# A change to a kernel

A Trainium2 kernel in raw Bass. Each change is traced through the code before it is run; then its result is given, and at the end why.

## The kernel

This version passes the check below. Parts that the changes do not touch are left out, as marked.

~~~python
import concourse.bass as bass
from concourse import mybir
from contextlib import ExitStack
FP32 = mybir.dt.float32
BF16 = mybir.dt.bfloat16
ALU = mybir.AluOpType
ACT = mybir.ActivationFunctionType
AX = mybir.AxisListType
P = 128
BATCH, CH, H = 128, 32, 512
PH = 4
Q = H // PH
TB = P // CH
TILES = BATCH // TB
KATT = 8
EXPERTS = 3
RANK = 40
GROUPS, TAPS = 4, 9
GC = CH // GROUPS
SLOTS = TAPS + 2 * (PH - 1)
HID = 1376
HK = (HID + P - 1) // P
HL = HID - (HK - 1) * P
CHUNKS = [(0, 464), (464, 464), (928, 448)]
NC = len(CHUNKS)
CW = 464
EGROUPS = [(0, 4), (4, 8), (8, HK)]
EPS = 1e-5
MAGIC = 12582912.0
U1, U2 = 4, 2
STAGE0 = 21
def build(nc, x, condT, w0, b0, w1c, b1, w2c, b2, kw, bias_k, wbT, b_base, enc, coefs, masks, fT,
          convw, cwT, fside, fw1, fw3, fw2, out):
    ctx = ExitStack()
    with ctx:
        def sb(name, shape, dt):
            return ctx.enter_context(nc.sbuf_tensor(name, shape, dt))
        def sem(name):
            return ctx.enter_context(nc.semaphore(name))
        x1_all = sb("x1_all", [P, TILES, H], FP32)
        zq_all = sb("zq_all", [P, TILES, PH, P], BF16)
        up_q = [sb(f"up_q{n}", [P, PH, HID], BF16) for n in range(2)]
        down_q = sb("down_q", [P, HK, H], BF16)
        step = sb("step", [P, TILES], FP32)
        ident = sb("ident", [P, P], FP32)
        wsum = sb("wsum", [P, 3, 2], FP32)
        wtot = sb("wtot", [P, 3, 2], FP32)
        wmean = sb("wmean", [P, 3], FP32)
        whalf = sb("whalf", [P, 2, 3], FP32)
        REGION = 10240
        region = sb("region", [P, REGION], FP32)
        used = [0]
        def cut(n):
            used[0] += n
            assert used[0] <= REGION, used[0]
            return region[:, used[0] - n:used[0]]
        mixw = cut(TILES * P).rearrange("p (t c) -> p t c", t=TILES)
# ... lines 58 to 61 left out
        used[0] = 0
        gate = cut(2 * HID).rearrange("p (s n) -> p s n", s=2)
        g = cut(2 * HID).rearrange("p (s n) -> p s n", s=2)
        gq = cut(2 * HID).rearrange("p (s n) -> p s n", s=2)
        hT = cut(HK * P).bitcast(BF16).rearrange("p (s k c) -> p s k c", s=2, k=HK)
        used[0] = used1
        yT = [sb(f"yT{s}", [P, PH, P], FP32) for s in range(2)]
# ... lines 69 to 76 left out
        neg = sb("neg", [P, HID], BF16)
        ft_sb = x1_all[:, 0:4, :]
        wb_sb = x1_all[:, 4:8, :]
        cf_sb = x1_all[:, 8, 0:EXPERTS * PH * RANK].rearrange("p (e n) -> p e n", e=EXPERTS)
        mcf = x1_all[:, 9, 0:EXPERTS * PH * RANK].rearrange("p (e n) -> p e n", e=EXPERTS)
        cfs = x1_all[:, 10, 0:2 * PH * RANK].rearrange("p (a n) -> p a n", a=2)
        mk_sb = x1_all[:, 11, 0:EXPERTS * PH * RANK // 4].bitcast(mybir.dt.uint8).rearrange("p (e n) -> p e n", e=EXPERTS)
        cond_sb = x1_all[:, 12, 0:BATCH]
        w0_sb = x1_all[:, 12, 128:256]
        w1c_sb = x1_all[:, 12, 256:384]
        h1_sb = x1_all[:, 13, 0:128]
        h2_sb = x1_all[:, 13, 128:256]
        w2c_sb = x1_all[:, 13, 256:264]
        cw_sb = x1_all[:, 13, 264:296]
        b0_sb = x1_all[:, 13, 296:297]
        b1_sb = x1_all[:, 13, 297:298]
        nmax = x1_all[:, 13, 298:299]
        esum = x1_all[:, 13, 299:300]
        einv = x1_all[:, 13, 300:301]
        e_sb = x1_all[:, 13, 304:312]
        att = x1_all[:, 13, 312:320]
        b2_sb = x1_all[0:1, 13, 320:328]
        fs_sb = x1_all[0:1, 13, 328:360]
        ones1 = x1_all[0:1, 13, 384:512]
        enc_sb = x1_all[0:RANK, 14, :]
        g_sb = x1_all[0:RANK, 15, :]
        attT = x1_all[0:KATT, 16, 0:BATCH]
        bk_sb = x1_all[0:KATT, 16, 128:160]
        cbv = x1_all[:, 16, 192:256]
        cbr = x1_all[:, 16, 256:384].rearrange("p (a n) -> p a n", a=2)
        cbs = x1_all[:, 16, 384:480].bitcast(BF16).rearrange("p (k a n) -> p k a n", k=3, a=2)
        kwr = zq_all[0:KATT, 8:24, :, :].rearrange("p t r c -> p (t r c)").bitcast(FP32).rearrange(
            "p (o j i) -> p o j i", o=CH, j=TB)
        bb_sb = x1_all[0:1, 17, :]
        bbr = x1_all[0:1, 18:20, :]
        bbs = x1_all[0:1, 20, :].bitcast(BF16)[:, 0:H]
        bbs2 = x1_all[0:1, 20, :].bitcast(BF16)[:, H:2 * H]
        bbs3 = x1_all[0:1, 19, :].bitcast(BF16)
        bb3 = sb("bb3", [P, H], BF16)
        sel = sb("sel", [P, 2, P], BF16)
        stage = x1_all[:, STAGE0:TILES, :].rearrange("p t n -> p (t n)")[:, 0:PH * HID]
        stage2 = x1_all[:, STAGE0:TILES, :].rearrange("p t n -> p (t n)")[:, 0:HK * H]
        ps = ctx.enter_context(nc.psum_tensor("ps", [P, 8, 512], FP32))
        ld_cond = sem("ld_cond")
        ld_fold = sem("ld_fold")
        ld_wb = sem("ld_wb")
        ld_bb = sem("ld_bb")
        ld_conv = sem("ld_conv")
        ld_rows = sem("ld_rows")
        zeroed = sem("zeroed")
# ... lines 127 to 129 left out
        attT_mm, aggb_mm, aggw_mm = sem("attT_mm"), sem("aggb_mm"), sem("aggw_mm")
        nmax_done, att_done, attT_done, cb_done = sem("nmax_done"), sem("att_done"), sem("attT_done"), sem("cb_done")
        bb_done, cfs_done, g_mm, g_ev = sem("bb_done"), sem("cfs_done"), sem("g_mm"), sem("g_ev")
        weff_mm, weff_ev, mix_ev, ctx_ev = sem("weff_mm"), sem("weff_ev"), sem("mix_ev"), sem("ctx_ev")
        ld_w = sem("ld_w")
        w_abs = sem("w_abs")
        pool0 = sem("pool0")
        w_free = sem("w_free")
        x_loaded = [sem(f"x_loaded{s}") for s in range(U1)]
        shuffled = [sem(f"shuffled{s}") for s in range(2)]
        yT_mm, yT_ev = sem("yT_mm"), sem("yT_ev")
        x1_mm, x1_done = sem("x1_mm"), sem("x1_done")
        z_mm, zmax_done, zmaxT_mm = sem("z_mm"), sem("zmax_done"), sem("zmaxT_mm")
        mraw_done, step_done, scale_done = sem("mraw_done"), sem("step_done"), sem("scale_done")
        srep_mm, srep_done, zs_done, zq_done = sem("srep_mm"), sem("srep_done"), sem("zs_done"), sem("zq_done")
        steps_kept = sem("steps_kept")
        deq_done, rowdeq_done = sem("deq_done"), sem("rowdeq_done")
        up_mm, gate_done, g_done = sem("up_mm"), sem("gate_done"), sem("g_done")
        gmax_done, gstep_done, gscale_done, gdeq_done = sem("gmax_done"), sem("gstep_done"), sem("gscale_done"), sem("gdeq_done")
        gq_done, hT_mm, hT_done = sem("gq_done"), sem("hT_mm"), sem("hT_done")
        down_mm, y_done, stored = sem("down_mm"), sem("y_done"), sem("stored")
        deq = sb("deq", [P, TILES, 2], FP32)
        rowdeq = sb("rowdeq", [P, 2, 2], FP32)
        gst = sb("gst", [P, 2, 4], FP32)
        def mix_copy(copy, half, j):
            src = ps[32 * j:32 * j + 32, 4 * half:4 * half + 4, :].rearrange(
                "p k (o t j) -> p (k o) t j", t=TILES, j=TB)[:, :, :, j]
            dst = mixw[32 * j:32 * j + 32, :, j * CH + 16 * half:j * CH + 16 * half + 16].rearrange("p t o -> p o t")
            return copy(dst, src)
        block = ctx.enter_context(nc.Block())
        @block.sync
        def _(sp):
            for dst, src in ((cond_sb, condT), (w0_sb, w0), (b0_sb, b0), (w1c_sb, w1c), (b1_sb, b1),
                             (w2c_sb, w2c), (b2_sb, b2), (cw_sb, cwT), (fs_sb, fside), (bk_sb, bias_k)):
                sp.dma_start(dst, src).then_inc(ld_cond, 16)
            for j in range(TB):
                sp.dma_start(kwr[:, :, j, :], kw).then_inc(ld_cond, 16)
            sp.dma_start(bb_sb, b_base).then_inc(ld_bb, 16)
            for t in range(U1):
                sp.dma_start(xs[:, t], x[t]).then_inc(x_loaded[t], 16)
            sp.wait_ge(zeroed, 1)
            sp.wait_ge(bb_done, 1)
            for k, part in enumerate((bbs, bbs2, bbs3[:, 0:H])):
                sp.dma_start(bb3[k:k + 1, :], part).then_inc(ld_rows, 16)
            sp.wait_ge(cb_done, 1)
            for a in range(2):
                for k in range(3):
                    sp.dma_start(rows6[3 * a + k:3 * a + k + 1, :].rearrange("p (b o) -> p b o", b=BATCH),
                                 cbs[:, k, a, :]).then_inc(ld_rows, 16)
            def shuffle(k, u):
                d = 2 + u
                s, tile = d % 2, 4 * k + d
                sp.wait_ge(x1_done, tile + 1)
                for b in range(TB):
                    sp.dma_start(x1p[s][:, b, 1:Q + 1],
                                 x1_all[b * CH:(b + 1) * CH, tile, :]).then_inc(shuffled[s], 16)
                if not (isinstance(k, int) and tile + U1 >= TILES):
                    sp.dma_start(xs[:, d % U1], x[tile + U1]).then_inc(x_loaded[d % U1], 16)
            shuffle(0, -2)
            shuffle(0, -1)
            with sp.Fori(0, 6) as k:
                for u in range(U1):
                    shuffle(k, u)
            for u in range(6):
                shuffle(6, u)
            with sp.Fori(0, TILES) as t:
                sp.wait_ge(y_done, t + 1)
                sp.dma_start(out[t], x1_all[:, t, :]).then_inc(stored, 16)
            sp.wait_ge(stored, 16 * TILES)
        @block.gpsimd
        def _(pool):
            n = [0]
            def link(ins):
                n[0] += 1
                ins.then_inc(pool0, 1)
                pool.wait_ge(pool0, n[0])
            nc.gpsimd.memset(bb3[:], 0.0)
            link(nc.gpsimd.memset(rows6, 0.0))
            nc.gpsimd.memset(ones1, 1.0)
            nc.gpsimd.memset(sel[:], 0.0).then_inc(pool0, 1)
            n[0] += 1
            nc.gpsimd.memset(ident[:], 0.0).then_inc(pool0, 1)
            n[0] += 1
            pool.wait_ge(pool0, n[0])
            nc.gpsimd.memset(sel[0:3, 0, :], 1.0)
            link(nc.gpsimd.memset(sel[0:6, 1, :], 1.0))
            nc.gpsimd.memset(sel[0:3, 1, :], 0.0)
            link(nc.gpsimd.affine_select(out=ident[:], in_=ident[:], compare_op=ALU.not_equal, fill=1.0,
                                         base=0, pattern=[[-1, P]], channel_multiplier=1))
            link(nc.gpsimd.memset(toep[:], 0.0))
            nc.gpsimd.memset(mixw, 0.0)
            nc.gpsimd.memset(x1p[0][:], 0.0)
            nc.gpsimd.memset(x1p[1][:], 0.0)
            link(nc.gpsimd.memset(wsum[:], 0.0))
            nc.gpsimd.nop().then_inc(zeroed, 1)
            for w in range(3):
                pool.wait_ge(w_abs, 2 * (w + 1))
                link(nc.gpsimd.partition_all_reduce(wtot[:, w, :], wsum[:, w, :], P, bass.bass_isa.ReduceOp.add))
                link(nc.gpsimd.tensor_tensor(wmean[:, w:w + 1], wtot[:, w, 0:1], wtot[:, w, 1:2], ALU.add))
                link(nc.gpsimd.tensor_scalar(wmean[:, w:w + 1], wmean[:, w:w + 1], 1.0 / (H * HID), EPS,
                                             ALU.mult, ALU.max))
                link(nc.gpsimd.tensor_scalar(whalf[:, 0, w:w + 1], wmean[:, w:w + 1], 0.5, None, ALU.mult))
                link(nc.gpsimd.tensor_scalar(whalf[:, 1, w:w + 1], wmean[:, w:w + 1], -0.5, None, ALU.mult))
                if w < 2:
                    parts = [(P, stage[:, r * HID:(r + 1) * HID], up_q[w][:, r, :], HID) for r in range(PH)]
                else:
                    parts = [(P, stage2[:, 2 * c * H:2 * (c + 1) * H],
                              down_q[:, 2 * c:2 * c + 2, :].rearrange("p k n -> p (k n)"), 2 * H)
                             for c in range((HK - 1) // 2)]
                    parts.append((HL, stage2[0:HL, (HK - 1) * H:HK * H], down_q[0:HL, HK - 1, :], H))
                for rows, src, dst, width in parts:
                    link(nc.gpsimd.tensor_scalar(neg[0:rows, 0:width], src, whalf[0:rows, 1, w:w + 1], None, ALU.is_lt))
                    link(nc.gpsimd.tensor_scalar(dst, src, whalf[0:rows, 0, w:w + 1], None, ALU.is_gt))
                    last = nc.gpsimd.tensor_tensor(dst, dst, neg[0:rows, 0:width], ALU.subtract)
                    link(last)
                nc.gpsimd.nop().then_inc(w_free, 1)
        @block.scalar
        def _(act):
            act.dma_start(cf_sb, coefs).then_inc(ld_fold, 16)
            act.dma_start(mk_sb, masks).then_inc(ld_fold, 16)
            act.dma_start(ft_sb, fT).then_inc(ld_fold, 16)
            act.dma_start(enc_sb, enc).then_inc(ld_fold, 16)
            act.dma_start(wb_sb, wbT).then_inc(ld_wb, 16)
            act.wait_ge(ld_cond, 16 * 14)
            act.wait_ge(h1_mm, 1)
            nc.scalar.activation(h1_sb, ps[:, 6, 0:BATCH], ACT.Gelu, bias=b0_sb).then_inc(h1_act, 1)
            act.wait_ge(h2_mm, 1)
            nc.scalar.activation(h2_sb, ps[:, 6, 128:256], ACT.Gelu, bias=b1_sb).then_inc(h2_act, 1)
            act.wait_ge(zeroed, 1)
            for r in range(PH):
                for gr in range(GROUPS):
                    p0 = gr * GC * PH + r
                    act.dma_start(toep[p0:p0 + (GC - 1) * PH + 1:PH, PH - 1 + r:PH - 1 + r + TAPS, gr * GC:(gr + 1) * GC],
                                  convw[gr]).then_inc(ld_conv, 16)
            act.wait_ge(nmax_done, 1)
            nc.scalar.activation(e_sb, ps[:, 7, 0:KATT], ACT.Exp, bias=nmax, accum_out=esum).then_inc(exp_act, 1)
            for half in range(2):
                act.wait_ge(aggw_mm, half + 1)
                for j in (2, 3):
                    mix_copy(nc.scalar.copy, half, j).then_inc(mix_ev, 1)
            for w, src in enumerate((fw1, fw3, fw2)):
                if w:
                    act.wait_ge(w_free, w)
                if w < 2:
                    for r in range(PH):
                        act.dma_start(stage[:, r * HID:(r + 1) * HID], src[:, r, :]).then_inc(ld_w, 16)
                    act.wait_ge(ld_w, 16 * PH * (w + 1))
                    nc.scalar.activation(up_q[w][:].rearrange("p r n -> p (r n)"), stage, ACT.Abs,
                                         accum_out=wsum[:, w, 0:1]).then_inc(w_abs, 2)
                else:
                    full = (HK - 1) * P
                    act.dma_start(stage2[:, 0:(HK - 1) * H].rearrange("p (k n) -> p k n", n=H),
                                  src[0:full, :].rearrange("(k p) n -> p k n", p=P)).then_inc(ld_w, 16)
                    act.dma_start(stage2[0:HL, (HK - 1) * H:HK * H], src[full:HID, :]).then_inc(ld_w, 16)
                    act.wait_ge(ld_w, 16 * (2 * PH + 2))
                    nc.scalar.activation(down_q[:, 0:HK - 1, :].rearrange("p k n -> p (k n)"),
                                         stage2[:, 0:(HK - 1) * H], ACT.Abs, accum_out=wsum[:, 2, 0:1]).then_inc(w_abs, 1)
                    nc.scalar.activation(down_q[0:HL, HK - 1, :], stage2[0:HL, (HK - 1) * H:HK * H], ACT.Abs,
                                         accum_out=wsum[0:HL, 2, 1:2]).then_inc(w_abs, 1)
            def silu(k, u, c):
                t = 2 * k + u
                c0, width = CHUNKS[c]
                bank = 2 * ((NC * u + c) % 2)
                act.wait_ge(up_mm, NC * t + c + 1)
                if c == 0:
                    act.wait_ge(rowdeq_done, t + 1)
                nc.scalar.activation(gate[:, u, c0:c0 + width], ps[:, bank, 0:width], ACT.Silu,
                                     scale=rowdeq[:, u, 0:1]).then_inc(gate_done, 1)
            def evacuate(k, u):
                t = 2 * k + u
                s = u % 2
                for e, (k0, k1) in enumerate(EGROUPS):
                    act.wait_ge(hT_mm, NC * t + e + 1)
                    if e == 0 and not (isinstance(k, int) and t < 2):
                        act.wait_ge(down_mm, t - 1)
                    rows = [(P, k0, k1)] if k1 < HK else [(P, k0, k1 - 1), (HL, k1 - 1, k1)]
                    for p, a, b in rows:
                        ins = nc.scalar.activation(
                            hT[0:p, s, a:b, :].rearrange("p k c -> p (k c)"),
                            ps[0:p, 4 + e, (a - k0) * P:(b - k0) * P], ACT.Copy, bias=-MAGIC)
                    ins.then_inc(hT_done, 1)
            def act_step(k, u, first=False):
                silu(k, u, 0)
                silu(k, u, 1)
                if not first:
                    evacuate(*((k, 0) if u else (k - 1, 1)))
                silu(k, u, 2)
# ... lines 317 to 323 left out
        def _(dve):
            n = [0]
            def link(ins):
                n[0] += 1
                ins.then_inc(dve0, 1)
                dve.wait_ge(dve0, n[0])
            V = nc.vector
            dve.wait_ge(ld_bb, 16)
            link(V.tensor_copy(bbs, bb_sb))
            link(V.tensor_tensor(bbr[:, 0, :], bb_sb, bbs, ALU.subtract))
            link(V.tensor_copy(bbs2, bbr[:, 0, :]))
            link(V.tensor_tensor(bbr[:, 0, :], bbr[:, 0, :], bbs2, ALU.subtract))
            V.tensor_copy(bbs3[:, 0:H], bbr[:, 0, :]).then_inc(bb_done, 1)
            dve.wait_ge(ld_fold, 64)
            link(V.tensor_tensor(mcf, cf_sb, mk_sb, ALU.mult))
# ... lines 339 to 359 left out
            link(V.tensor_tensor(cbr[:, :, CH:2 * CH], cbr[:, :, 0:CH], cbs[:, 1], ALU.subtract))
            V.tensor_copy(cbs[:, 2], cbr[:, :, CH:2 * CH]).then_inc(cb_done, 1)
            dve.wait_ge(zeroed, 1)
            for half in range(2):
                dve.wait_ge(aggw_mm, half + 1)
                for j in (0, 1):
                    mix_copy(V.tensor_copy, half, j).then_inc(mix_ev, 1)
            dve.wait_ge(ld_rows, 16 * 9)
            def absmax_z(k, d):
                t = 4 * k + d
                dve.wait_ge(z_mm, t + 1)
                V.tensor_reduce(zmax[:].rearrange("p (b c) -> p b c", b=TB),
                                ps[:, 4 + d % 2, :].rearrange("p (b r c) -> p b c r", b=TB, r=PH),
                                AX.X, ALU.max, apply_absolute_value=True).then_inc(zmax_done, 1)
            def row_scale(k, d):
                t = 4 * k + d
                dve.wait_ge(zmaxT_mm, t + 1)
                V.tensor_reduce(mraw[:], ps[:, 6 + d % 2, 0:P], AX.X, ALU.max).then_inc(mraw_done, 1)
                dve.wait_ge(mraw_done, t + 1)
                V.tensor_scalar(step1[:], mraw[:], EPS, 1.0 / 127.0, ALU.max, ALU.mult).then_inc(step_done, 1)
                dve.wait_ge(step_done, t + 1)
                V.reciprocal(scale[:, d % 2:d % 2 + 1], step1[:]).then_inc(scale_done, 1)
                V.tensor_copy(step[:, bass.ds(t, 1)], step1[:]).then_inc(steps_kept, 1)
            def add_residual(k, d):
                t = 4 * k + d
                dve.wait_ge(x1_mm, t + 1)
                V.tensor_tensor(x1_all[:, t, :], ps[:, 2 + d % 2, :],
                                xs[:, d % U1].rearrange("p r q -> p (r q)"), ALU.add).then_inc(x1_done, 1)
            def evac_y(k, d):
                t = 4 * k + d
                dve.wait_ge(yT_mm, t + 1)
                V.tensor_copy(yT[d % 2][:].rearrange("p r c -> p (r c)"), ps[:, d % 2, :]).then_inc(yT_ev, 1)
# ... lines 392 to 431 left out
            def row_factors(k, u):
                t = 2 * k + u
                V.tensor_copy(rowdeq[:, u, :], deq[:, t, :]).then_inc(rowdeq_done, 1)
            def gated(k, u, c):
                t = 2 * k + u
                c0, width = CHUNKS[c]
                bank = 2 * ((NC * u + c) % 2) + 1
                if c == 0:
                    dve.wait_ge(rowdeq_done, t + 1)
                dve.wait_ge(gate_done, NC * t + c + 1)
                if c == 0 and not (isinstance(k, int) and t < 2):
                    dve.wait_ge(gq_done, t - 1)
                V.scalar_tensor_tensor(g[:, u, c0:c0 + width], ps[:, bank, 0:width], rowdeq[:, u, 1:2],
                                       gate[:, u, c0:c0 + width], ALU.mult, ALU.mult).then_inc(g_done, 1)
            def quantise_g(k, u):
                t = 2 * k + u
                dve.wait_ge(g_done, NC * (t + 1))
                V.tensor_reduce(gst[:, u, 0:1], g[:, u, :], AX.X, ALU.max, apply_absolute_value=True).then_inc(gmax_done, 1)
                dve.wait_ge(gmax_done, t + 1)
                V.tensor_scalar(gst[:, u, 1:2], gst[:, u, 0:1], EPS, 1.0 / 127.0, ALU.max, ALU.mult).then_inc(gstep_done, 1)
                dve.wait_ge(gstep_done, t + 1)
                V.reciprocal(gst[:, u, 2:3], gst[:, u, 1:2]).then_inc(gscale_done, 1)
                dve.wait_ge(gscale_done, t + 1)
                if not (isinstance(k, int) and t < 2):
                    dve.wait_ge(hT_mm, NC * (t - 1))
                V.tensor_scalar(gq[:, u, :], g[:, u, :], gst[:, u, 2:3], MAGIC, ALU.mult, ALU.add).then_inc(gq_done, 1)
                V.tensor_scalar(gst[:, u, 3:4], gst[:, u, 1:2], wmean[:, 2:3], None, ALU.mult).then_inc(gdeq_done, 1)
            def finish(k, u):
                t = 2 * k + u
                dve.wait_ge(down_mm, t + 1)
                dve.wait_ge(gdeq_done, t + 1)
                V.scalar_tensor_tensor(x1_all[:, t, :], ps[:, 7, :], gst[:, u, 3:4], x1_all[:, t, :],
                                       ALU.mult, ALU.add).then_inc(y_done, 1)
            def dve_step2(k, u, first=False, last=False):
                for c in range(NC):
                    gated(k, u, c)
                if not last:
                    row_factors(*((k + 1, 0) if u else (k, 1)))
                quantise_g(k, u)
                if not first:
                    finish(*((k, 0) if u else (k - 1, 1)))
# ... lines 473 to 481 left out
        @block.tensor
        def _(pe):
            mm = nc.tensor.matmul
            pe.wait_ge(ld_cond, 16 * 14)
            mm(ps[:, 6, 0:BATCH], w0_sb, cond_sb, start=True, stop=True).then_inc(h1_mm, 1)
            pe.wait_ge(zeroed, 1)
            mm(ps[:, 5, CH:2 * CH], cond_sb, cw_sb, start=True, stop=False)
            mm(ps[:, 5, CH:2 * CH], ones1, fs_sb, start=False, stop=True).then_inc(ctx_mm, 1)
            pe.wait_ge(h1_act, 1)
            mm(ps[:, 6, 128:256], w1c_sb, h1_sb, start=True, stop=True).then_inc(h2_mm, 1)
            pe.wait_ge(cfs_done, 1)
            pe.wait_ge(ld_fold, 64)
# ... lines 494 to 501 left out
            for r in range(PH):
                mm(ps[:, r, :], enc_sb[:, r * Q:(r + 1) * Q], g_sb, start=True, stop=True).then_inc(weff_mm, 1)
            pe.wait_ge(att_done, 1)
            nc.tensor.transpose(ps[0:KATT, 7, 128:256], att, ident[:]).then_inc(attT_mm, 1)
            pe.wait_ge(attT_done, 1)
            mm(ps[:, 5, 0:CH], attT, bk_sb, start=True, stop=True).then_inc(aggb_mm, 1)
            pe.wait_ge(weff_ev, PH)
            pe.wait_ge(cb_done, 1)
            for o in range(CH):
                last = mm(ps[:, o // 4, (o % 4) * BATCH:(o % 4 + 1) * BATCH],
                          kwr[:, o].rearrange("p j i -> p (j i)"), attT, start=True, stop=True)
                if o % 16 == 15:
                    last.then_inc(aggw_mm, 1)
            pe.wait_ge(mix_ev, 8)
            pe.wait_ge(ld_rows, 16 * 9)
            pe.wait_ge(ld_conv, 16 * PH * GROUPS)
            def mix(k, d):
                t = 4 * k + d
                o = ps[:, d % 2, :]
                pe.wait_ge(x_loaded[d % U1], 16 * (k + d // U1 + 1))
                if not (isinstance(k, int) and t < 2):
                    pe.wait_ge(yT_ev, t - 1)
                rows = rows6[:, bass.ds(t * P, P)].rearrange("p (one c) -> p one c", one=1).to_broadcast([P, PH, P])
                mm(o, sel[:, 0, :], rows, start=True, stop=False)
                for r in range(PH):
                    last = mm(o[:, r * P:(r + 1) * P], xs[:, d % U1, r, :], mixw[:, t, :],
                              start=False, stop=(r == PH - 1))
                last.then_inc(yT_mm, 1)
# ... lines 530 to 553 left out
            def transpose_max(k, d):
                t = 4 * k + d
                pe.wait_ge(zmax_done, t + 1)
                nc.tensor.transpose(ps[:, 6 + d % 2, 0:P], zmax[:], ident[:]).then_inc(zmaxT_mm, 1)
            def spread_scale(k, d):
                t = 4 * k + d
                pe.wait_ge(scale_done, t + 1)
                nc.tensor.transpose(ps[:, 6 + d % 2, 128:256], scale[:, d % 2:d % 2 + 1].to_broadcast([P, P]),
                                    ident[:]).then_inc(srep_mm, 1)
# ... lines 563 to 596 left out
            def transpose_g(k, u):
                t = 2 * k + u
                pe.wait_ge(gq_done, t + 1)
                for e, (k0, k1) in enumerate(EGROUPS):
                    if not (isinstance(k, int) and t < 1):
                        pe.wait_ge(hT_done, NC * (t - 1) + e + 1)
                    for c in range(k0, k1):
                        w = P if c < HK - 1 else HL
                        last = nc.tensor.transpose(ps[0:w, 4 + e, (c - k0) * P:(c - k0 + 1) * P],
                                                   gq[:, u, c * P:c * P + w], ident[:])
                    last.then_inc(hT_mm, 1)
            def down(k, u):
                t = 2 * k + u
                if not (isinstance(k, int) and t < 1):
                    pe.wait_ge(y_done, t)
                for e, (k0, k1) in enumerate(EGROUPS):
                    pe.wait_ge(hT_done, NC * t + e + 1)
                    for c in range(k0, k1):
                        w = P if c < HK - 1 else HL
                        last = mm(ps[:, 7, :], hT[0:w, u, c, :], down_q[0:w, c, :],
                                  start=(c == 0), stop=(c == HK - 1))
                last.then_inc(down_mm, 1)
            def pe_step2(k, u, first=False):
                before = (k, 0) if u else (k - 1, 1)
                up(k, u, 0)
                up(k, u, 1)
                if not first:
                    transpose_g(*before)
                up(k, u, 2)
                if not first:
                    down(*before)
# ... lines 628 to 634 left out
def fourier():
    import numpy as np
    n = np.arange(H)
    f = np.zeros((H, H))
    f[0] = np.sqrt(H) / H
    for k in range(1, (H - 1) // 2 + 1):
        angle = 2 * np.pi * ((k * n) % H) / H
        f[2 * k - 1] = np.sqrt(H / 2.0) * 2 / H * np.cos(angle)
        f[2 * k] = np.sqrt(H / 2.0) * 2 / H * np.sin(angle)
    f[H - 1] = np.sqrt(H) / H * np.where(n % 2, -1.0, 1.0)
    return (f * 0.5).astype(np.float32)
def kernel(**inputs):
# ... lines 647 to 650 left out
    def phase(m):
        return m.reshape(m.shape[:-1] + (Q, PH)).swapaxes(-1, -2).reshape(m.shape)
    def chunked(m):
        return m.reshape(-1, P, m.shape[-1]).transpose(1, 0, 2)
    def per_expert(c0, c1):
        c = np.concatenate([c0, c1], axis=-1)
        return c.reshape(EXPERTS, PH, P, RANK).transpose(2, 0, 1, 3).reshape(P, EXPERTS, PH * RANK)
    arrays = {
        "x": phase(a["x"]).reshape(TILES, P, PH, Q),
        "condT": a["cond_128"].T,
        "w0": a["L0_cond_W0"], "b0": a["L0_cond_b0"].reshape(P, 1),
        "w1c": a["L0_cond_W1"], "b1": a["L0_cond_b1"].reshape(P, 1),
        "w2c": a["L0_cond_W2"], "b2": a["L0_cond_b2"].reshape(1, KATT),
        "kw": a["L0_cond_weight"].reshape(KATT, CH, CH), "bias_k": a["L0_cond_bias_k"],
        "wbT": chunked(phase(phase(a["L0_ffn_W_base"]).T)),
        "b_base": phase(a["L0_ffn_b_base"]).reshape(1, H),
        "enc": phase(np.concatenate([a["L0_ffn_enc0"], a["L0_ffn_enc1"]])),
        "coefs": per_expert(a["L0_ffn_coefs0"], a["L0_ffn_coefs1"]),
        "masks": per_expert(a["L0_ffn_mask0"], a["L0_ffn_mask1"]),
        "fT": chunked(phase(fourier())),
        "convw": a["L1_cond_weight"].reshape(GROUPS, GC, GC, TAPS)[..., ::-1].transpose(0, 2, 3, 1),
        "cwT": a["L1_cond_c_weight"].T, "fside": a["fside_S_0"].reshape(1, CH),
        "fw1": a["L1_ffn_w1"].T.reshape(Q, PH, HID), "fw3": a["L1_ffn_w3"].T.reshape(Q, PH, HID),
        "fw2": phase(a["L1_ffn_w2"].T),
    }
    nc = bacc.Bacc("TRN2", target_bir_lowering=False, num_devices=1)
    feeds, args = {}, []
    for name, m in arrays.items():
        feeds["in_" + name] = np.ascontiguousarray(m)
        args.append(nc.dram_tensor("in_" + name, m.shape, mybir.dt.from_np(m.dtype), kind="ExternalInput").ap())
    args.append(nc.dram_tensor("out", (TILES, P, H), FP32, kind="ExternalOutput").ap())
# ... lines 682 to 686 left out
~~~

## The check

Each version is built for the chip and then run in the instruction-level simulator with its race detector on. The run must end, and the outputs must be finite and agree with the reference within bounds. A version can fail by a data race, a semaphore race, a deadlock, NaN or inf, wrong values, a read of memory that it has not written, or a refusal by the build. The simulator fills memory that was never written with NaN and refuses most reads of bytes that still belong to an earlier tile.

## Change 1, to the kernel above

~~~diff
--- before.py
+++ after.py
@@ -25,12 +25,13 @@
 NC = len(CHUNKS)
 CW = 464
 EGROUPS = [(0, 4), (4, 8), (8, HK)]
+COND_OPS = 3 * P + KATT + CH + 2
+COND_ROWS = H + CH + KATT
 EPS = 1e-5
 MAGIC = 12582912.0
 U1, U2 = 4, 2
 STAGE0 = 21
-def build(nc, x, condT, w0, b0, w1c, b1, w2c, b2, kw, bias_k, wbT, b_base, enc, coefs, masks, fT,
-          convw, cwT, fside, fw1, fw3, fw2, out):
+def build(nc, x, cond_ops, cond_rows, expert_ops, wbT, enc, coefs, masks, fT, convw, fw1, fw3, fw2, out):
     ctx = ExitStack()
     with ctx:
         def sb(name, shape, dt):
@@ -43,6 +44,7 @@
         down_q = sb("down_q", [P, HK, H], BF16)
         step = sb("step", [P, TILES], FP32)
         ident = sb("ident", [P, P], FP32)
+        identb = sb("identb", [P, P], BF16)
         wsum = sb("wsum", [P, 3, 2], FP32)
         wtot = sb("wtot", [P, 3, 2], FP32)
         wmean = sb("wmean", [P, 3], FP32)
@@ -62,7 +64,8 @@
         used[0] = 0
         gate = cut(2 * HID).rearrange("p (s n) -> p s n", s=2)
         g = cut(2 * HID).rearrange("p (s n) -> p s n", s=2)
-        gq = cut(2 * HID).rearrange("p (s n) -> p s n", s=2)
+        gmag = cut(HID)
+        gq = cut(HID).bitcast(BF16).rearrange("p (s n) -> p s n", s=2)
         hT = cut(HK * P).bitcast(BF16).rearrange("p (s k c) -> p s k c", s=2, k=HK)
         used[0] = used1
         yT = [sb(f"yT{s}", [P, PH, P], FP32) for s in range(2)]
@@ -77,50 +80,50 @@
         neg = sb("neg", [P, HID], BF16)
         ft_sb = x1_all[:, 0:4, :]
         wb_sb = x1_all[:, 4:8, :]
-        cf_sb = x1_all[:, 8, 0:EXPERTS * PH * RANK].rearrange("p (e n) -> p e n", e=EXPERTS)
-        mcf = x1_all[:, 9, 0:EXPERTS * PH * RANK].rearrange("p (e n) -> p e n", e=EXPERTS)
+        cf_sb = x1_all[:, 9, 0:EXPERTS * PH * RANK].rearrange("p (e n) -> p e n", e=EXPERTS)
+        mcf = x1_all[:, 8, 0:EXPERTS * PH * RANK].rearrange("p (e n) -> p e n", e=EXPERTS)
         cfs = x1_all[:, 10, 0:2 * PH * RANK].rearrange("p (a n) -> p a n", a=2)
-        mk_sb = x1_all[:, 11, 0:EXPERTS * PH * RANK // 4].bitcast(mybir.dt.uint8).rearrange("p (e n) -> p e n", e=EXPERTS)
-        cond_sb = x1_all[:, 12, 0:BATCH]
-        w0_sb = x1_all[:, 12, 128:256]
-        w1c_sb = x1_all[:, 12, 256:384]
+        mk_sb = x1_all[:, 14, 0:EXPERTS * PH * RANK // 4].bitcast(mybir.dt.uint8).rearrange("p (e n) -> p e n", e=EXPERTS)
+        co_sb = x1_all[:, 12, 0:COND_OPS]
+        cond_sb, w0_sb, w1c_sb = (co_sb[:, n * P:(n + 1) * P] for n in range(3))
+        w2c_sb = co_sb[:, 3 * P:3 * P + KATT]
+        cw_sb = co_sb[:, 3 * P + KATT:3 * P + KATT + CH]
+        b0_sb = co_sb[:, COND_OPS - 2:COND_OPS - 1]
+        b1_sb = co_sb[:, COND_OPS - 1:COND_OPS]
         h1_sb = x1_all[:, 13, 0:128]
         h2_sb = x1_all[:, 13, 128:256]
-        w2c_sb = x1_all[:, 13, 256:264]
-        cw_sb = x1_all[:, 13, 264:296]
-        b0_sb = x1_all[:, 13, 296:297]
-        b1_sb = x1_all[:, 13, 297:298]
         nmax = x1_all[:, 13, 298:299]
         esum = x1_all[:, 13, 299:300]
         einv = x1_all[:, 13, 300:301]
         e_sb = x1_all[:, 13, 304:312]
         att = x1_all[:, 13, 312:320]
-        b2_sb = x1_all[0:1, 13, 320:328]
-        fs_sb = x1_all[0:1, 13, 328:360]
         ones1 = x1_all[0:1, 13, 384:512]
-        enc_sb = x1_all[0:RANK, 14, :]
-        g_sb = x1_all[0:RANK, 15, :]
+        cr_sb = x1_all[0:1, 17:19, :].rearrange("p a n -> p (a n)")[:, 0:COND_ROWS]
+        bb_sb, fs_sb, b2_sb = cr_sb[:, 0:H], cr_sb[:, H:H + CH], cr_sb[:, H + CH:COND_ROWS]
+        enc_sb = x1_all[0:RANK, 18, :]
+        g_sb = x1_all[0:RANK, 11, :]
         attT = x1_all[0:KATT, 16, 0:BATCH]
-        bk_sb = x1_all[0:KATT, 16, 128:160]
+        eo_sb = zq_all[0:KATT, 8:13, :, :].rearrange("p t r c -> p (t r c)").bitcast(FP32)[:, 0:CH * CH + CH]
+        kw_sb = eo_sb[:, 0:CH * CH].rearrange("p (o one i) -> p o one i", o=CH, one=1)
+        bk_sb = eo_sb[:, CH * CH:CH * CH + CH]
         cbv = x1_all[:, 16, 192:256]
         cbr = x1_all[:, 16, 256:384].rearrange("p (a n) -> p a n", a=2)
         cbs = x1_all[:, 16, 384:480].bitcast(BF16).rearrange("p (k a n) -> p k a n", k=3, a=2)
-        kwr = zq_all[0:KATT, 8:24, :, :].rearrange("p t r c -> p (t r c)").bitcast(FP32).rearrange(
-            "p (o j i) -> p o j i", o=CH, j=TB)
-        bb_sb = x1_all[0:1, 17, :]
-        bbr = x1_all[0:1, 18:20, :]
+        bbr = x1_all[0:1, 19:20, :]
         bbs = x1_all[0:1, 20, :].bitcast(BF16)[:, 0:H]
         bbs2 = x1_all[0:1, 20, :].bitcast(BF16)[:, H:2 * H]
-        bbs3 = x1_all[0:1, 19, :].bitcast(BF16)
+        bbs3 = x1_all[0:1, 15, :].bitcast(BF16)
         bb3 = sb("bb3", [P, H], BF16)
         sel = sb("sel", [P, 2, P], BF16)
         stage = x1_all[:, STAGE0:TILES, :].rearrange("p t n -> p (t n)")[:, 0:PH * HID]
         stage2 = x1_all[:, STAGE0:TILES, :].rearrange("p t n -> p (t n)")[:, 0:HK * H]
         ps = ctx.enter_context(nc.psum_tensor("ps", [P, 8, 512], FP32))
+        gT = ps[:, 4:6, :].rearrange("p k n -> p (k n)").bitcast(BF16)
         ld_cond = sem("ld_cond")
         ld_fold = sem("ld_fold")
         ld_wb = sem("ld_wb")
-        ld_bb = sem("ld_bb")
+        ld_rows1 = sem("ld_rows1")
+        ld_exp = sem("ld_exp")
         ld_conv = sem("ld_conv")
         ld_rows = sem("ld_rows")
         zeroed = sem("zeroed")
@@ -134,6 +137,9 @@
         ld_w = sem("ld_w")
         w_abs = sem("w_abs")
         pool0 = sem("pool0")
+        w_half = sem("w_half")
+        w_sign = sem("w_sign")
+        w_above = sem("w_above")
         w_free = sem("w_free")
         x_loaded = [sem(f"x_loaded{s}") for s in range(U1)]
         shuffled = [sem(f"shuffled{s}") for s in range(2)]
@@ -143,14 +149,23 @@
         mraw_done, step_done, scale_done = sem("mraw_done"), sem("step_done"), sem("scale_done")
         srep_mm, srep_done, zs_done, zq_done = sem("srep_mm"), sem("srep_done"), sem("zs_done"), sem("zq_done")
         steps_kept = sem("steps_kept")
+        gpart_done = sem("gpart_done")
         deq_done, rowdeq_done = sem("deq_done"), sem("rowdeq_done")
         up_mm, gate_done, g_done = sem("up_mm"), sem("gate_done"), sem("g_done")
         gmax_done, gstep_done, gscale_done, gdeq_done = sem("gmax_done"), sem("gstep_done"), sem("gscale_done"), sem("gdeq_done")
-        gq_done, hT_mm, hT_done = sem("gq_done"), sem("hT_mm"), sem("hT_done")
+        gmag_done, gq_done, hT_mm, hT_done = sem("gmag_done"), sem("gq_done"), sem("hT_mm"), sem("hT_done")
         down_mm, y_done, stored = sem("down_mm"), sem("y_done"), sem("stored")
         deq = sb("deq", [P, TILES, 2], FP32)
         rowdeq = sb("rowdeq", [P, 2, 2], FP32)
+        gmax = sb("gmax", [P, NC], FP32)
         gst = sb("gst", [P, 2, 4], FP32)
+        def weight_parts(w):
+            if w < 2:
+                return [(P, stage[:, r * HID:(r + 1) * HID], up_q[w][:, r, :], HID) for r in range(PH)]
+            parts = [(P, stage2[:, 2 * c * H:2 * (c + 1) * H],
+                      down_q[:, 2 * c:2 * c + 2, :].rearrange("p k n -> p (k n)"), 2 * H)
+                     for c in range((HK - 1) // 2)]
+            return parts + [(HL, stage2[0:HL, (HK - 1) * H:HK * H], down_q[0:HL, HK - 1, :], H)]
         def mix_copy(copy, half, j):
             src = ps[32 * j:32 * j + 32, 4 * half:4 * half + 4, :].rearrange(
                 "p k (o t j) -> p (k o) t j", t=TILES, j=TB)[:, :, :, j]
@@ -159,12 +174,9 @@
         block = ctx.enter_context(nc.Block())
         @block.sync
         def _(sp):
-            for dst, src in ((cond_sb, condT), (w0_sb, w0), (b0_sb, b0), (w1c_sb, w1c), (b1_sb, b1),
-                             (w2c_sb, w2c), (b2_sb, b2), (cw_sb, cwT), (fs_sb, fside), (bk_sb, bias_k)):
-                sp.dma_start(dst, src).then_inc(ld_cond, 16)
-            for j in range(TB):
-                sp.dma_start(kwr[:, :, j, :], kw).then_inc(ld_cond, 16)
-            sp.dma_start(bb_sb, b_base).then_inc(ld_bb, 16)
+            sp.dma_start(co_sb, cond_ops).then_inc(ld_cond, 16)
+            sp.dma_start(cr_sb, cond_rows).then_inc(ld_rows1, 16)
+            sp.dma_start(eo_sb, expert_ops).then_inc(ld_exp, 16)
             for t in range(U1):
                 sp.dma_start(xs[:, t], x[t]).then_inc(x_loaded[t], 16)
             sp.wait_ge(zeroed, 1)
@@ -217,11 +229,13 @@
             link(nc.gpsimd.affine_select(out=ident[:], in_=ident[:], compare_op=ALU.not_equal, fill=1.0,
                                          base=0, pattern=[[-1, P]], channel_multiplier=1))
             link(nc.gpsimd.memset(toep[:], 0.0))
+            link(nc.gpsimd.tensor_copy(identb[:], ident[:]))
             nc.gpsimd.memset(mixw, 0.0)
             nc.gpsimd.memset(x1p[0][:], 0.0)
             nc.gpsimd.memset(x1p[1][:], 0.0)
             link(nc.gpsimd.memset(wsum[:], 0.0))
             nc.gpsimd.nop().then_inc(zeroed, 1)
+            above = 0
             for w in range(3):
                 pool.wait_ge(w_abs, 2 * (w + 1))
                 link(nc.gpsimd.partition_all_reduce(wtot[:, w, :], wsum[:, w, :], P, bass.bass_isa.ReduceOp.add))
@@ -230,27 +244,51 @@
                                              ALU.mult, ALU.max))
                 link(nc.gpsimd.tensor_scalar(whalf[:, 0, w:w + 1], wmean[:, w:w + 1], 0.5, None, ALU.mult))
                 link(nc.gpsimd.tensor_scalar(whalf[:, 1, w:w + 1], wmean[:, w:w + 1], -0.5, None, ALU.mult))
-                if w < 2:
-                    parts = [(P, stage[:, r * HID:(r + 1) * HID], up_q[w][:, r, :], HID) for r in range(PH)]
-                else:
-                    parts = [(P, stage2[:, 2 * c * H:2 * (c + 1) * H],
-                              down_q[:, 2 * c:2 * c + 2, :].rearrange("p k n -> p (k n)"), 2 * H)
-                             for c in range((HK - 1) // 2)]
-                    parts.append((HL, stage2[0:HL, (HK - 1) * H:HK * H], down_q[0:HL, HK - 1, :], H))
-                for rows, src, dst, width in parts:
+                nc.gpsimd.nop().then_inc(w_half, 1)
+                for rows, src, dst, width in weight_parts(w):
                     link(nc.gpsimd.tensor_scalar(neg[0:rows, 0:width], src, whalf[0:rows, 1, w:w + 1], None, ALU.is_lt))
-                    link(nc.gpsimd.tensor_scalar(dst, src, whalf[0:rows, 0, w:w + 1], None, ALU.is_gt))
-                    last = nc.gpsimd.tensor_tensor(dst, dst, neg[0:rows, 0:width], ALU.subtract)
-                    link(last)
+                    above += 1
+                    pool.wait_ge(w_above, above)
+                    link(nc.gpsimd.tensor_tensor(dst, dst, neg[0:rows, 0:width], ALU.subtract))
                 nc.gpsimd.nop().then_inc(w_free, 1)
         @block.scalar
         def _(act):
+            def weight_load(w):
+                src = (fw1, fw3, fw2)[w]
+                if w < 2:
+                    for r in range(PH):
+                        act.dma_start(stage[:, r * HID:(r + 1) * HID], src[:, r, :]).then_inc(ld_w, 16)
+                else:
+                    full = (HK - 1) * P
+                    act.dma_start(stage2[:, 0:(HK - 1) * H].rearrange("p (k n) -> p k n", n=H),
+                                  src[0:full, :].rearrange("(k p) n -> p k n", p=P)).then_inc(ld_w, 16)
+                    act.dma_start(stage2[0:HL, (HK - 1) * H:HK * H], src[full:HID, :]).then_inc(ld_w, 16)
+            def weight_sum(w):
+                if w < 2:
+                    act.wait_ge(ld_w, 16 * PH * (w + 1))
+                    nc.scalar.activation(up_q[w][:].rearrange("p r n -> p (r n)"), stage, ACT.Abs,
+                                         accum_out=wsum[:, w, 0:1]).then_inc(w_abs, 2)
+                else:
+                    act.wait_ge(ld_w, 16 * (2 * PH + 2))
+                    nc.scalar.activation(down_q[:, 0:HK - 1, :].rearrange("p k n -> p (k n)"),
+                                         stage2[:, 0:(HK - 1) * H], ACT.Abs, accum_out=wsum[:, 2, 0:1]).then_inc(w_abs, 1)
+                    nc.scalar.activation(down_q[0:HL, HK - 1, :], stage2[0:HL, (HK - 1) * H:HK * H], ACT.Abs,
+                                         accum_out=wsum[0:HL, 2, 1:2]).then_inc(w_abs, 1)
+            def weight_signs(w):
+                act.wait_ge(w_half, w + 1)
+                for rows, src, dst, width in weight_parts(w):
+                    nc.scalar.activation(dst, src, ACT.Sign, bias=whalf[0:rows, 1, w:w + 1]).then_inc(w_sign, 1)
+                    signs[0] += 1
+                    act.wait_ge(w_sign, signs[0])
+                    nc.scalar.activation(dst, dst, ACT.Relu).then_inc(w_above, 1)
+            signs = [0]
             act.dma_start(cf_sb, coefs).then_inc(ld_fold, 16)
             act.dma_start(mk_sb, masks).then_inc(ld_fold, 16)
             act.dma_start(ft_sb, fT).then_inc(ld_fold, 16)
             act.dma_start(enc_sb, enc).then_inc(ld_fold, 16)
             act.dma_start(wb_sb, wbT).then_inc(ld_wb, 16)
-            act.wait_ge(ld_cond, 16 * 14)
+            weight_load(0)
+            act.wait_ge(ld_cond, 16)
             act.wait_ge(h1_mm, 1)
             nc.scalar.activation(h1_sb, ps[:, 6, 0:BATCH], ACT.Gelu, bias=b0_sb).then_inc(h1_act, 1)
             act.wait_ge(h2_mm, 1)
@@ -267,25 +305,13 @@
                 act.wait_ge(aggw_mm, half + 1)
                 for j in (2, 3):
                     mix_copy(nc.scalar.copy, half, j).then_inc(mix_ev, 1)
-            for w, src in enumerate((fw1, fw3, fw2)):
-                if w:
-                    act.wait_ge(w_free, w)
+            weight_sum(0)
+            for w in range(3):
+                weight_signs(w)
                 if w < 2:
-                    for r in range(PH):
-                        act.dma_start(stage[:, r * HID:(r + 1) * HID], src[:, r, :]).then_inc(ld_w, 16)
-                    act.wait_ge(ld_w, 16 * PH * (w + 1))
-                    nc.scalar.activation(up_q[w][:].rearrange("p r n -> p (r n)"), stage, ACT.Abs,
-                                         accum_out=wsum[:, w, 0:1]).then_inc(w_abs, 2)
-                else:
-                    full = (HK - 1) * P
-                    act.dma_start(stage2[:, 0:(HK - 1) * H].rearrange("p (k n) -> p k n", n=H),
-                                  src[0:full, :].rearrange("(k p) n -> p k n", p=P)).then_inc(ld_w, 16)
-                    act.dma_start(stage2[0:HL, (HK - 1) * H:HK * H], src[full:HID, :]).then_inc(ld_w, 16)
-                    act.wait_ge(ld_w, 16 * (2 * PH + 2))
-                    nc.scalar.activation(down_q[:, 0:HK - 1, :].rearrange("p k n -> p (k n)"),
-                                         stage2[:, 0:(HK - 1) * H], ACT.Abs, accum_out=wsum[:, 2, 0:1]).then_inc(w_abs, 1)
-                    nc.scalar.activation(down_q[0:HL, HK - 1, :], stage2[0:HL, (HK - 1) * H:HK * H], ACT.Abs,
-                                         accum_out=wsum[0:HL, 2, 1:2]).then_inc(w_abs, 1)
+                    act.wait_ge(w_free, w + 1)
+                    weight_load(w + 1)
+                    weight_sum(w + 1)
             def silu(k, u, c):
                 t = 2 * k + u
                 c0, width = CHUNKS[c]
@@ -304,9 +330,8 @@
                         act.wait_ge(down_mm, t - 1)
                     rows = [(P, k0, k1)] if k1 < HK else [(P, k0, k1 - 1), (HL, k1 - 1, k1)]
                     for p, a, b in rows:
-                        ins = nc.scalar.activation(
-                            hT[0:p, s, a:b, :].rearrange("p k c -> p (k c)"),
-                            ps[0:p, 4 + e, (a - k0) * P:(b - k0) * P], ACT.Copy, bias=-MAGIC)
+                        ins = nc.scalar.copy(hT[0:p, s, a:b, :].rearrange("p k c -> p (k c)"),
+                                             gT[0:p, a * P:b * P])
                     ins.then_inc(hT_done, 1)
             def act_step(k, u, first=False):
                 silu(k, u, 0)
@@ -328,7 +353,7 @@
                 ins.then_inc(dve0, 1)
                 dve.wait_ge(dve0, n[0])
             V = nc.vector
-            dve.wait_ge(ld_bb, 16)
+            dve.wait_ge(ld_rows1, 16)
             link(V.tensor_copy(bbs, bb_sb))
             link(V.tensor_tensor(bbr[:, 0, :], bb_sb, bbs, ALU.subtract))
             link(V.tensor_copy(bbs2, bbr[:, 0, :]))
@@ -443,10 +468,13 @@
                     dve.wait_ge(gq_done, t - 1)
                 V.scalar_tensor_tensor(g[:, u, c0:c0 + width], ps[:, bank, 0:width], rowdeq[:, u, 1:2],
                                        gate[:, u, c0:c0 + width], ALU.mult, ALU.mult).then_inc(g_done, 1)
+                dve.wait_ge(g_done, NC * t + c + 1)
+                V.tensor_reduce(gmax[:, c:c + 1], g[:, u, c0:c0 + width], AX.X, ALU.max,
+                                apply_absolute_value=True).then_inc(gpart_done, 1)
             def quantise_g(k, u):
                 t = 2 * k + u
-                dve.wait_ge(g_done, NC * (t + 1))
-                V.tensor_reduce(gst[:, u, 0:1], g[:, u, :], AX.X, ALU.max, apply_absolute_value=True).then_inc(gmax_done, 1)
+                dve.wait_ge(gpart_done, NC * (t + 1))
+                V.tensor_reduce(gst[:, u, 0:1], gmax[:], AX.X, ALU.max).then_inc(gmax_done, 1)
                 dve.wait_ge(gmax_done, t + 1)
                 V.tensor_scalar(gst[:, u, 1:2], gst[:, u, 0:1], EPS, 1.0 / 127.0, ALU.max, ALU.mult).then_inc(gstep_done, 1)
                 dve.wait_ge(gstep_done, t + 1)
@@ -454,13 +482,15 @@
                 dve.wait_ge(gscale_done, t + 1)
                 if not (isinstance(k, int) and t < 2):
                     dve.wait_ge(hT_mm, NC * (t - 1))
-                V.tensor_scalar(gq[:, u, :], g[:, u, :], gst[:, u, 2:3], MAGIC, ALU.mult, ALU.add).then_inc(gq_done, 1)
+                V.tensor_scalar(gmag, g[:, u, :], gst[:, u, 2:3], MAGIC, ALU.mult, ALU.add).then_inc(gmag_done, 1)
+                dve.wait_ge(gmag_done, t + 1)
+                V.tensor_scalar(gq[:, u, :], gmag, MAGIC, None, ALU.subtract).then_inc(gq_done, 1)
                 V.tensor_scalar(gst[:, u, 3:4], gst[:, u, 1:2], wmean[:, 2:3], None, ALU.mult).then_inc(gdeq_done, 1)
             def finish(k, u):
                 t = 2 * k + u
                 dve.wait_ge(down_mm, t + 1)
                 dve.wait_ge(gdeq_done, t + 1)
-                V.scalar_tensor_tensor(x1_all[:, t, :], ps[:, 7, :], gst[:, u, 3:4], x1_all[:, t, :],
+                V.scalar_tensor_tensor(x1_all[:, t, :], ps[:, 6 + u, :], gst[:, u, 3:4], x1_all[:, t, :],
                                        ALU.mult, ALU.add).then_inc(y_done, 1)
             def dve_step2(k, u, first=False, last=False):
                 for c in range(NC):
@@ -482,9 +512,10 @@
         @block.tensor
         def _(pe):
             mm = nc.tensor.matmul
-            pe.wait_ge(ld_cond, 16 * 14)
+            pe.wait_ge(ld_cond, 16)
             mm(ps[:, 6, 0:BATCH], w0_sb, cond_sb, start=True, stop=True).then_inc(h1_mm, 1)
             pe.wait_ge(zeroed, 1)
+            pe.wait_ge(ld_rows1, 16)
             mm(ps[:, 5, CH:2 * CH], cond_sb, cw_sb, start=True, stop=False)
             mm(ps[:, 5, CH:2 * CH], ones1, fs_sb, start=False, stop=True).then_inc(ctx_mm, 1)
             pe.wait_ge(h1_act, 1)
@@ -504,12 +535,13 @@
             pe.wait_ge(att_done, 1)
             nc.tensor.transpose(ps[0:KATT, 7, 128:256], att, ident[:]).then_inc(attT_mm, 1)
             pe.wait_ge(attT_done, 1)
+            pe.wait_ge(ld_exp, 16)
             mm(ps[:, 5, 0:CH], attT, bk_sb, start=True, stop=True).then_inc(aggb_mm, 1)
             pe.wait_ge(weff_ev, PH)
             pe.wait_ge(cb_done, 1)
             for o in range(CH):
                 last = mm(ps[:, o // 4, (o % 4) * BATCH:(o % 4 + 1) * BATCH],
-                          kwr[:, o].rearrange("p j i -> p (j i)"), attT, start=True, stop=True)
+                          kw_sb[:, o].to_broadcast([KATT, TB, CH]), attT, start=True, stop=True)
                 if o % 16 == 15:
                     last.then_inc(aggw_mm, 1)
             pe.wait_ge(mix_ev, 8)
@@ -602,18 +634,17 @@
                         pe.wait_ge(hT_done, NC * (t - 1) + e + 1)
                     for c in range(k0, k1):
                         w = P if c < HK - 1 else HL
-                        last = nc.tensor.transpose(ps[0:w, 4 + e, (c - k0) * P:(c - k0 + 1) * P],
-                                                   gq[:, u, c * P:c * P + w], ident[:])
+                        last = nc.tensor.transpose(gT[0:w, c * P:(c + 1) * P], gq[:, u, c * P:c * P + w], identb[:])
                     last.then_inc(hT_mm, 1)
             def down(k, u):
                 t = 2 * k + u
-                if not (isinstance(k, int) and t < 1):
-                    pe.wait_ge(y_done, t)
+                if not (isinstance(k, int) and t < 2):
+                    pe.wait_ge(y_done, t - 1)
                 for e, (k0, k1) in enumerate(EGROUPS):
                     pe.wait_ge(hT_done, NC * t + e + 1)
                     for c in range(k0, k1):
                         w = P if c < HK - 1 else HL
-                        last = mm(ps[:, 7, :], hT[0:w, u, c, :], down_q[0:w, c, :],
+                        last = mm(ps[:, 6 + u, :], hT[0:w, u, c, :], down_q[0:w, c, :],
                                   start=(c == 0), stop=(c == HK - 1))
                 last.then_inc(down_mm, 1)
             def pe_step2(k, u, first=False):
@@ -657,19 +688,17 @@
         return c.reshape(EXPERTS, PH, P, RANK).transpose(2, 0, 1, 3).reshape(P, EXPERTS, PH * RANK)
     arrays = {
         "x": phase(a["x"]).reshape(TILES, P, PH, Q),
-        "condT": a["cond_128"].T,
-        "w0": a["L0_cond_W0"], "b0": a["L0_cond_b0"].reshape(P, 1),
-        "w1c": a["L0_cond_W1"], "b1": a["L0_cond_b1"].reshape(P, 1),
-        "w2c": a["L0_cond_W2"], "b2": a["L0_cond_b2"].reshape(1, KATT),
-        "kw": a["L0_cond_weight"].reshape(KATT, CH, CH), "bias_k": a["L0_cond_bias_k"],
+        "cond_ops": np.concatenate([a["cond_128"].T, a["L0_cond_W0"], a["L0_cond_W1"], a["L0_cond_W2"],
+                                    a["L1_cond_c_weight"].T, a["L0_cond_b0"].reshape(P, 1),
+                                    a["L0_cond_b1"].reshape(P, 1)], axis=1),
+        "cond_rows": np.concatenate([phase(a["L0_ffn_b_base"]), a["fside_S_0"], a["L0_cond_b2"]]).reshape(1, COND_ROWS),
+        "expert_ops": np.concatenate([a["L0_cond_weight"].reshape(KATT, CH * CH), a["L0_cond_bias_k"]], axis=1),
         "wbT": chunked(phase(phase(a["L0_ffn_W_base"]).T)),
-        "b_base": phase(a["L0_ffn_b_base"]).reshape(1, H),
         "enc": phase(np.concatenate([a["L0_ffn_enc0"], a["L0_ffn_enc1"]])),
         "coefs": per_expert(a["L0_ffn_coefs0"], a["L0_ffn_coefs1"]),
         "masks": per_expert(a["L0_ffn_mask0"], a["L0_ffn_mask1"]),
         "fT": chunked(phase(fourier())),
         "convw": a["L1_cond_weight"].reshape(GROUPS, GC, GC, TAPS)[..., ::-1].transpose(0, 2, 3, 1),
-        "cwT": a["L1_cond_c_weight"].T, "fside": a["fside_S_0"].reshape(1, CH),
         "fw1": a["L1_ffn_w1"].T.reshape(Q, PH, HID), "fw3": a["L1_ffn_w3"].T.reshape(Q, PH, HID),
         "fw2": phase(a["L1_ffn_w2"].T),
     }
~~~

### Trace

1. The hunks in order.
- Constants: `COND_OPS = 3 * P + KATT + CH + 2` = 384+8+32+2 = 426. `COND_ROWS = H + CH + KATT` = 552. `build` takes packed arguments.
- `identb` (bf16) is new.
- Region cuts: `gmag` is added and `gq` becomes bf16.
- `x1_all` scratch map: cf 9, mcf 8, mask 14, co 12, cr 17:19, enc 18, g 11, bbr 19, bbs3 15. The kernel weights move to `eo_sb` in `zq_all` tiles 8:13. `gT` is a bf16 view of PSUM banks 4 and 5.
- Semaphores: `ld_rows1`, `ld_exp`, `w_half`, `w_sign`, `w_above`, `gpart_done`, `gmag_done`. `gmax` and `weight_parts` are new.
- Sync: 15 loads become 3. Pool: `identb` copy, and the `is_gt` step leaves Pool.
- Scalar: the weight load, sum and sign helpers; the first weight matrix (`fw1`) loads early; `evacuate` copies from `gT`.
- Vector: partial maxima, two-step rounding, `finish` on bank 6+u.
- Tensor: new waits, broadcast stationary operand, bf16 transposes, `down` on bank 6+u.
- Host: the arrays are concatenated.

2. Region space. gate 2752, g 2752, gmag 1376, gq 1376 and hT 11*128 = 1408 words give 9664, below 10240. The bitcast of 1376 words gives 2752 bf16, which splits as 2 by 1376. This closes.

3. Packed column operand. `co_sb` has 426 columns in row 12: cond 0:128, w0 128:256, w1 256:384, w2 384:392, cw 392:424, b0 424, b1 425. The host concatenation has the same order: cond, W0, W1, W2, c_weight, b0, b1. One DMA gives `ld_cond` 16, and both waits ask for 16. No disagreement.

4. Expert operand. `eo_sb` needs 32*32+32 = 1056 words; five tiles of 512 bf16 hold 1280 words. `pe.wait_ge(ld_exp, 16)` stands before the first reader, the `bk_sb` matmul, and the `kw_sb` matmuls follow on the same queue. The slice `kw_sb[:, o]` is [8, 1, 32], broadcast to [8, 4, 32], which gives the 128 columns that the four replicas formerly held. `spread_scale` already hands a step-0 broadcast to the array.

5. Packed row operand. `cr_sb = x1_all[0:1, 17:19, :]...[:, 0:552]` lies on partition 0. Elements 0:512 fill row 17 and hold b_base. Elements 512:544 are `fs_sb`, so they fall in row 18, columns 0:32. Elements 544:552 are `b2_sb`, row 18, columns 32:40.

Who else uses row 18? `enc_sb = x1_all[0:RANK, 18, :]` covers partitions 0 to 39, all 512 columns of row 18. Partition 0, columns 0:40 belong to both: 160 bytes.

The writers are `sp.dma_start(cr_sb, cond_rows).then_inc(ld_rows1, 16)` as the second instruction on the sync queue, and `act.dma_start(enc_sb, enc).then_inc(ld_fold, 16)` as the fourth on the scalar queue. Neither queue has a wait before its DMA. Is there any edge between them? None is possible: nothing precedes either except other unwaited DMA starts. The Trainium skill's DMA page says that nothing orders DMAs across the engines and that only a completion semaphore orders them. The two writes therefore race on the same bytes.

The readers do not help. The PE reads `fs_sb` after `ld_rows1` ≥ 16, with no wait on `ld_fold` in the printed lines before it, so it also races with the enc write. It reads `enc_sb` after both. Whichever DMA lands last, one of the two operands is damaged: either fside and b2 hold enc values, or enc row 0 holds fside and b2. Wrong values would follow, but the unordered pair exists on every schedule and comes first.

6. The other moved rows. Mask in row 14 takes 120 words; enc has left that row. g moves to row 11, which the mask left. bbs3 in row 15 takes the place g left. bbr is row 19 alone, where bbs3 used to share 18:20. Rows 8 and 9 are swapped by name only in the printed lines; parts of the fold are left out. No second overlap appears: 16 holds attT, cbv, cbr and cbs as before.

7. Early `weight_load(0)`. `stage` has 5504 words from row 21, ending inside row 31. No prologue name reaches row 21 or above, so the early load meets nothing. `weight_sum(0)` still waits `ld_w` ≥ 64.

8. Sign path. For w=0, Pool computes `whalf`, waits through `link`, then the nop raises `w_half` to 1. Scalar waits for it, writes Sign, waits `w_sign` 1, and writes Relu with `w_above` 1. Pool waits `w_above` 1 before the subtract. Part totals are 4, 4 and 6, so both counters end at 14. Sign(x - half) through Relu is 1 exactly when x > half. Loading w=1 needs `w_free` ≥ 1, and Scalar's own reads of `stage` were awaited through `w_sign`. This closes.

9. Quantising. `gpart_done` is 3 after tile 0, 6 after tile 1 and 96 after tile 31; `quantise_g` waits for NC*(t+1), the same counts. `gmax` is reused by the next tile only after `gmax_done` ≥ t+1. Adding MAGIC in fp32 and subtracting leaves integers up to 127, exact in bf16.

10. Transposes. `gT` puts chunks 0 to 7 (2048 bytes) in bank 4 and chunks 8 to 10 in bank 5. Data, identity and output are all bf16, as the PSUM page allows for a transpose, and each run of 128 is even and aligned.

Does a bank now have two engines in it? Group 0 ends with `last.then_inc(hT_mm, 1)`, after which Scalar may copy chunks 0:4 out of bank 4. The PE continues at once with group 1, chunks 4 to 7, also in bank 4; its only wait is `hT_done` ≥ NC*(t-1)+2, which concerns the previous tile. Formerly group 0 was in bank 4 and group 1 in bank 5. The PSUM page states that a TensorE write and a ScalarE read in one bank and quadrant at once collide even at disjoint columns. This is a second fault, of the same class, and much later.

11. `down` on bank 6+u. Tile 2 waits `y_done` ≥ 1, so tile 0's reader of bank 6 is finished; tile 31 waits ≥ 30, covering tile 29 on bank 7. This is sufficient.

12. Weighing. conv, dve_step, ffn0, kernel, pe_step and quantise_z are partly unseen, and nothing found rests on them. The row 18 overlap of step 5 lies at the very start and is unordered on every schedule; the bank 4 sharing of step 10 comes afterwards. No operand was found that the build should refuse. The forecast is a data race between the `cr_sb` load (or its `fs_sb` reader) and the `enc_sb` load.

Verdict before the run: it fails with a data race (chance of passing: 3 in 100).

### Result

The version was refused by the build.

~~~text
AssertionError: matmul: the stationary operand (lhsT) lowers to [[8192, 8], [0, 4], [1, 32]], which must be a [K, M] pattern with exactly one free dimension (got 3 dims including the partition dim); slice or rearrange lhsT so its free dims merge (the compiler back end: "RHS AP can only have one free dimension")
  line 711, in kernel: build(nc, *args)
  line 512, in build: @block.tensor
  line 543, in _: last = mm(ps[:, o // 4, (o % 4) * BATCH:(o % 4 + 1) * BATCH],
~~~

## Trying a fix

The message concerns the `aggw_mm` matmul at line 543. Its stationary operand `kw_sb[:, o].to_broadcast([KATT, TB, CH])` lowers to [[8192, 8], [0, 4], [1, 32]]: 8 partitions, then a step of 0 counted 4 times, then 32 elements. Step 0 cannot merge with step 1, so two free dimensions remain where one is allowed. The change set this off by replacing the replicated `kwr`; step 4 missed it. A repair can supply 128 contiguous columns per `o`. Replicating inside the packed host array keeps one weight load and needs 32*128 = 4096 words, exactly tiles 8:24 as before; `bk_sb` returns to its old place in row 16. The refusal hid the faults of steps 5 and 10, mended too: row 18 overlap, and bank 4 shared by groups 0 and 1.

~~~diff
--- before.py
+++ after.py
@@ -101,10 +101,9 @@
         cr_sb = x1_all[0:1, 17:19, :].rearrange("p a n -> p (a n)")[:, 0:COND_ROWS]
         bb_sb, fs_sb, b2_sb = cr_sb[:, 0:H], cr_sb[:, H:H + CH], cr_sb[:, H + CH:COND_ROWS]
-        enc_sb = x1_all[0:RANK, 18, :]
+        enc_sb = x1_all[0:RANK, 15, :]
         g_sb = x1_all[0:RANK, 11, :]
         attT = x1_all[0:KATT, 16, 0:BATCH]
-        eo_sb = zq_all[0:KATT, 8:13, :, :].rearrange("p t r c -> p (t r c)").bitcast(FP32)[:, 0:CH * CH + CH]
-        kw_sb = eo_sb[:, 0:CH * CH].rearrange("p (o one i) -> p o one i", o=CH, one=1)
-        bk_sb = eo_sb[:, CH * CH:CH * CH + CH]
+        kw_sb = zq_all[0:KATT, 8:24, :, :].rearrange("p t r c -> p (t r c)").bitcast(FP32)
+        bk_sb = x1_all[0:KATT, 16, 128:160]
         cbv = x1_all[:, 16, 192:256]
         cbr = x1_all[:, 16, 256:384].rearrange("p (a n) -> p a n", a=2)
@@ -113,5 +112,5 @@
         bbs = x1_all[0:1, 20, :].bitcast(BF16)[:, 0:H]
         bbs2 = x1_all[0:1, 20, :].bitcast(BF16)[:, H:2 * H]
-        bbs3 = x1_all[0:1, 15, :].bitcast(BF16)
+        bbs3 = x1_all[0:1, 18, 256:512].bitcast(BF16)
         bb3 = sb("bb3", [P, H], BF16)
         sel = sb("sel", [P, 2, P], BF16)
@@ -177,5 +176,6 @@
             sp.dma_start(co_sb, cond_ops).then_inc(ld_cond, 16)
             sp.dma_start(cr_sb, cond_rows).then_inc(ld_rows1, 16)
-            sp.dma_start(eo_sb, expert_ops).then_inc(ld_exp, 16)
+            sp.dma_start(kw_sb, expert_ops[:, 0:CH * P]).then_inc(ld_exp, 16)
+            sp.dma_start(bk_sb, expert_ops[:, CH * P:CH * P + CH]).then_inc(ld_exp, 16)
             for t in range(U1):
                 sp.dma_start(xs[:, t], x[t]).then_inc(x_loaded[t], 16)
@@ -326,5 +326,5 @@
                 s = u % 2
                 for e, (k0, k1) in enumerate(EGROUPS):
-                    act.wait_ge(hT_mm, NC * t + e + 1)
+                    act.wait_ge(hT_mm, NC * t + max(e, 1) + 1)
                     if e == 0 and not (isinstance(k, int) and t < 2):
                         act.wait_ge(down_mm, t - 1)
@@ -536,5 +536,5 @@
             nc.tensor.transpose(ps[0:KATT, 7, 128:256], att, ident[:]).then_inc(attT_mm, 1)
             pe.wait_ge(attT_done, 1)
-            pe.wait_ge(ld_exp, 16)
+            pe.wait_ge(ld_exp, 32)
             mm(ps[:, 5, 0:CH], attT, bk_sb, start=True, stop=True).then_inc(aggb_mm, 1)
             pe.wait_ge(weff_ev, PH)
@@ -542,5 +542,5 @@
             for o in range(CH):
                 last = mm(ps[:, o // 4, (o % 4) * BATCH:(o % 4 + 1) * BATCH],
-                          kw_sb[:, o].to_broadcast([KATT, TB, CH]), attT, start=True, stop=True)
+                          kw_sb[:, o * P:(o + 1) * P], attT, start=True, stop=True)
                 if o % 16 == 15:
                     last.then_inc(aggw_mm, 1)
@@ -632,5 +632,5 @@
                 for e, (k0, k1) in enumerate(EGROUPS):
                     if not (isinstance(k, int) and t < 1):
-                        pe.wait_ge(hT_done, NC * (t - 1) + e + 1)
+                        pe.wait_ge(hT_done, NC * (t - 1) + max(e, 1) + 1)
                     for c in range(k0, k1):
                         w = P if c < HK - 1 else HL
@@ -693,5 +693,6 @@
                                     a["L0_cond_b1"].reshape(P, 1)], axis=1),
         "cond_rows": np.concatenate([phase(a["L0_ffn_b_base"]), a["fside_S_0"], a["L0_cond_b2"]]).reshape(1, COND_ROWS),
-        "expert_ops": np.concatenate([a["L0_cond_weight"].reshape(KATT, CH * CH), a["L0_cond_bias_k"]], axis=1),
+        "expert_ops": np.concatenate([np.repeat(a["L0_cond_weight"].reshape(KATT, CH, 1, CH), TB, axis=2).reshape(KATT, CH * P),
+                                      a["L0_cond_bias_k"]], axis=1),
         "wbT": chunked(phase(phase(a["L0_ffn_W_base"]).T)),
         "enc": phase(np.concatenate([a["L0_ffn_enc0"], a["L0_ffn_enc1"]])),
~~~

The stationary slice has one free dimension and the replicas' old order, and two loads give `ld_exp` 32. `enc_sb` has row 15 alone; `bbs3` takes words 256:512 of row 18, past the 40 words of `cr_sb`. The two engines now alternate on bank 4, and the hT counts stay at 3 per tile, so no new deadlock is expected. What remains is a fault in left-out lines or in the reuse of `gmag`. Passing is likely. Chance of passing: 77 in 100.

The patched version passed the check.

The run confirms that the flat stationary slice builds and that the patched version as a whole passes in the simulator; it was not run on a chip. This cures the fault for the check. It gives up part of the packing: the host array holds the kernel weights four times over, and sync starts four packed loads, not three. No run tested the row 18 and bank 4 hunks alone. The latter give up copying group 0 while group 1 is transposed.

## Why change 1 failed

The deciding rule comes from the message: the stationary operand must lower to exactly one free dimension. Two free dimensions merge only if the outer step equals the inner count times the inner step, here 32 * 1 = 32, and a broadcast makes the outer step 0.

The kernel before the change was protected by `kwr`, which stored four real copies, so `"p j i -> p (j i)"` merged into one run of 128.

On a chip. The build refuses this version, so no program exists and nothing reaches a chip.

The trace in hindsight. Step 4 went wrong. It worked out the shape [8, 4, 32], called it "the 128 columns", and leaned on `spread_scale`. That operand is `scale[:, d % 2:d % 2 + 1].to_broadcast([P, P])`, whose free part is a single dim of step 0, so it says nothing about a step-0 dim followed by a step-1 dim. Writing both operands as step and count pairs would have shown the difference. So would the `.rearrange("p j i -> p (j i)")` that the change removed.

Step 12 then stated that no operand was found that the build should refuse, and put the race of step 5 first, although a build refusal precedes any run.

The row 18 overlap of step 5 is real in the printed code, but no run showed it. Its words "Wrong values would follow" are firmer than the printed lines allow: the `enc_sb` load may land last but after the PE has read `fs_sb`, and then that read gets the right values. The reader of `b2_sb` is in left-out lines. The race does not depend on this. The patched version lacks it: `enc_sb` is in row 15, and `bbs3`, which was there, takes words 256:512 of row 18, clear of the 40 words of `cr_sb`.

The sharing of bank 4 in step 10 is also sound by the PSUM page, and no run showed it either. In the patched version groups 0 and 1 still share the bank, but both `max(e, 1)` waits keep the engines apart: Scalar starts its copies after both groups are transposed, and the PE returns to the bank after both are copied.

To carry over. When replicated storage for a matmul's stationary operand is replaced by a broadcast view, write the operand as step and count pairs and check that its free dims merge into one; a total of 128 columns is not enough.
